# Reworked when and from which queue the second-phase loads and the scratch clears are issued: FFN weights and residual `x` in pieces paced by the aggregation, and the zero fill of `xslot`/`yslot` moved to SP with a new zero source

A Trainium2 kernel in raw Bass, reviewed for correctness before it was run.

## The reference

~~~python
import numpy as np
import jax
import jax.numpy as jnp
def _softmax(x, axis=-1):
    return jax.nn.softmax(x, axis=axis)
def _gelu(x):
    return jax.nn.gelu(x, approximate=True)
def _silu(x):
    return jax.nn.silu(x)
def _sigmoid(x):
    return jax.nn.sigmoid(x)
def _layernorm(x, axis=-1, eps=1e-05):
    m = jnp.mean(x, axis=axis, keepdims=True)
    v = jnp.var(x, axis=axis, keepdims=True)
    return (x - m) / jnp.sqrt(v + eps)
def _scatter_add(tgt, idx, src, axis=0):
    return tgt.at[idx].add(src)
def _segment_sum(src, seg, n):
    return jax.ops.segment_sum(src, seg, n)
kernel_name = 'mk_gnn_ffn_d1_gnn_r8_ee07f5'
def setup_inputs(seed: int=0):
    np.random.seed(seed)
    _w = jnp.asarray
    def _rec_inputs():
        import jax
        import jax.numpy as jnp
        _gk = jax.random.key(seed)
        x = -0.0002117 + 1 * jax.random.normal(jax.random.fold_in(_gk, 1), (1250, 512), jnp.float32)
        src = jax.random.randint(jax.random.fold_in(_gk, 2), (20000,), 0, 1250, jnp.int32)
        dst = jax.random.randint(jax.random.fold_in(_gk, 3), (20000,), 0, 1250, jnp.int32)
        _o = jnp.argsort(dst, stable=True)
        src = src[_o]
        dst = dst[_o]
        edge_type_4 = jax.random.randint(jax.random.fold_in(_gk, 12), (20000,), 0, 4, jnp.int32)
        edge_weight = jax.random.uniform(jax.random.fold_in(_gk, 13), (20000,), jnp.float32, 0.0, 0.999995)
        return (x, src, dst, edge_type_4, edge_weight)
    x, src, dst, edge_type_4, edge_weight = _rec_inputs()
    def _L0_gnn_setup():
        import jax, jax.numpy as jnp
        import numpy as np
        DIM = 512
        NUM_REL = 4
        N_NODES = 6250
        N_EDGES = 20000
        def _layer_norm(x, g, b, eps=1e-05):
            mu = jnp.mean(x, axis=-1, keepdims=True)
            var = jnp.mean((x - mu) ** 2, axis=-1, keepdims=True)
            return (x - mu) * jax.lax.rsqrt(var + eps) * g + b
        key = jax.random.key(seed)
        ks = jax.random.split(key, 16)
        s = 1.0 / np.sqrt(DIM)
        inp = {'x': jax.random.normal(ks[0], (N_NODES, DIM), jnp.float32), 'edge_index': jax.random.randint(ks[1], (2, N_EDGES), 0, N_NODES, jnp.int32), 'edge_type': jax.random.randint(ks[2], (N_EDGES,), 0, NUM_REL, jnp.int32), 'edge_weight': jax.random.uniform(ks[3], (N_EDGES,), jnp.float32), 'W_self': jax.random.uniform(ks[4], (DIM, DIM), jnp.float32, -s, s), 'b_self': jnp.zeros((DIM,), jnp.float32), 'W_rel': jax.random.uniform(ks[5], (NUM_REL, DIM, DIM), jnp.float32, -s, s), 'b_rel': jnp.zeros((NUM_REL, DIM), jnp.float32), 'ln1_g': jnp.ones((DIM,), jnp.float32), 'ln1_b': jnp.zeros((DIM,), jnp.float32), 'ln2_g': jnp.ones((DIM,), jnp.float32), 'ln2_b': jnp.zeros((DIM,), jnp.float32), 'W_ffn1': jax.random.uniform(ks[6], (DIM, 2 * DIM), jnp.float32, -s, s), 'b_ffn1': jnp.zeros((2 * DIM,), jnp.float32), 'W_ffn2': jax.random.uniform(ks[7], (2 * DIM, DIM), jnp.float32, -1.0 / np.sqrt(2 * DIM), 1.0 / np.sqrt(2 * DIM)), 'b_ffn2': jnp.zeros((DIM,), jnp.float32)}
        return inp
    _L0_gnn_all = _L0_gnn_setup()
    _L0_gnn_in = {k: v for k, v in _L0_gnn_all.items() if k in ('W_self', 'b_self', 'W_rel', 'b_rel', 'ln1_g', 'ln1_b', 'ln2_g', 'ln2_b', 'W_ffn1', 'b_ffn1', 'W_ffn2', 'b_ffn2')}
    del _L0_gnn_all
    def _L0_ffn_setup():
        import jax, jax.numpy as jnp
        import numpy as np
        from jax import lax
        N_EXPERTS = 16
        TOP_K = 2
        D_MODEL = 512
        D_FF = 256
        key = jax.random.key(seed)
        ks = jax.random.split(key, 7)
        s_in = 1.0 / np.sqrt(D_MODEL)
        s_ff = 1.0 / np.sqrt(D_FF)
        x = jax.random.normal(ks[0], (2, 256, D_MODEL), dtype=jnp.float32)
        router_w = jax.random.uniform(ks[1], (N_EXPERTS, D_MODEL), jnp.float32, -s_in, s_in)
        router_b = jax.random.uniform(ks[2], (N_EXPERTS,), jnp.float32, -s_in, s_in)
        w1 = jax.random.uniform(ks[3], (N_EXPERTS, D_FF, D_MODEL), jnp.float32, -s_in, s_in)
        b1 = jax.random.uniform(ks[4], (N_EXPERTS, D_FF), jnp.float32, -s_in, s_in)
        w2 = jax.random.uniform(ks[5], (N_EXPERTS, D_MODEL, D_FF), jnp.float32, -s_ff, s_ff)
        b2 = jax.random.uniform(ks[6], (N_EXPERTS, D_MODEL), jnp.float32, -s_ff, s_ff)
        return {'x': x, 'router_w': router_w, 'router_b': router_b, 'w1': w1, 'b1': b1, 'w2': w2, 'b2': b2}
    _L0_ffn_all = _L0_ffn_setup()
    _L0_ffn_in = {k: v for k, v in _L0_ffn_all.items() if k in ('router_w', 'router_b', 'w1', 'b1', 'w2', 'b2')}
    del _L0_ffn_all
    return {'x': x, 'src': src, 'dst': dst, 'edge_type_4': edge_type_4, 'edge_weight': edge_weight, 'L0_gnn_W_self': _L0_gnn_in['W_self'], 'L0_gnn_b_self': _L0_gnn_in['b_self'], 'L0_gnn_W_rel': _L0_gnn_in['W_rel'], 'L0_gnn_b_rel': _L0_gnn_in['b_rel'], 'L0_gnn_ln1_g': _L0_gnn_in['ln1_g'], 'L0_gnn_ln1_b': _L0_gnn_in['ln1_b'], 'L0_gnn_ln2_g': _L0_gnn_in['ln2_g'], 'L0_gnn_ln2_b': _L0_gnn_in['ln2_b'], 'L0_gnn_W_ffn1': _L0_gnn_in['W_ffn1'], 'L0_gnn_b_ffn1': _L0_gnn_in['b_ffn1'], 'L0_gnn_W_ffn2': _L0_gnn_in['W_ffn2'], 'L0_gnn_b_ffn2': _L0_gnn_in['b_ffn2'], 'L0_ffn_router_w': _L0_ffn_in['router_w'], 'L0_ffn_router_b': _L0_ffn_in['router_b'], 'L0_ffn_w1': _L0_ffn_in['w1'], 'L0_ffn_b1': _L0_ffn_in['b1'], 'L0_ffn_w2': _L0_ffn_in['w2'], 'L0_ffn_b2': _L0_ffn_in['b2']}
def reference(x, src, dst, edge_type_4, edge_weight, L0_gnn_W_self, L0_gnn_b_self, L0_gnn_W_rel, L0_gnn_b_rel, L0_gnn_ln1_g, L0_gnn_ln1_b, L0_gnn_ln2_g, L0_gnn_ln2_b, L0_gnn_W_ffn1, L0_gnn_b_ffn1, L0_gnn_W_ffn2, L0_gnn_b_ffn2, L0_ffn_router_w, L0_ffn_router_b, L0_ffn_w1, L0_ffn_b1, L0_ffn_w2, L0_ffn_b2):
    import jax
    import jax.numpy as jnp
    def _L0_gnn_ref(x, edge_index, edge_type, edge_weight, W_self, b_self, W_rel, b_rel, ln1_g, ln1_b, ln2_g, ln2_b, W_ffn1, b_ffn1, W_ffn2, b_ffn2):
        import jax, jax.numpy as jnp
        import numpy as np
        DIM = 512
        NUM_REL = 4
        N_NODES = 6250
        N_EDGES = 20000
        def _layer_norm(x, g, b, eps=1e-05):
            mu = jnp.mean(x, axis=-1, keepdims=True)
            var = jnp.mean((x - mu) ** 2, axis=-1, keepdims=True)
            return (x - mu) * jax.lax.rsqrt(var + eps) * g + b
        n = x.shape[0]
        src, dst = (edge_index[0], edge_index[1])
        xs = x[src]
        total_msg = jnp.zeros_like(xs)
        for r in range(NUM_REL):
            w_r = jnp.where(edge_type == r, edge_weight, 0.0)
            total_msg = total_msg + (xs @ W_rel[r] + b_rel[r]) * w_r[:, None]
        agg = jax.ops.segment_sum(total_msg, dst, num_segments=n)
        deg = jax.ops.segment_sum(edge_weight, dst, num_segments=n)
        agg = agg / jnp.maximum(deg, 1.0)[:, None]
        h = x @ W_self + b_self + agg
        x1 = _layer_norm(x + h, ln1_g, ln1_b)
        ffn = jax.nn.gelu(x1 @ W_ffn1 + b_ffn1, approximate=False) @ W_ffn2 + b_ffn2
        out = _layer_norm(x1 + ffn, ln2_g, ln2_b)
        return out
    def _L0_ffn_ref(x, router_w, router_b, w1, b1, w2, b2):
        import jax, jax.numpy as jnp
        import numpy as np
        from jax import lax
        N_EXPERTS = 16
        TOP_K = 2
        D_MODEL = 512
        D_FF = 256
        B, S, D = x.shape
        xt = x.reshape(-1, D)
        logits = xt @ router_w.T + router_b
        probs = jax.nn.softmax(logits, axis=-1)
        topk_p, topk_i = lax.top_k(probs, TOP_K)
        onehot = jax.nn.one_hot(topk_i, N_EXPERTS, dtype=probs.dtype)
        gates = jnp.sum(onehot * topk_p[..., None], axis=1)
        def expert_step(acc, packed):
            w1e, b1e, w2e, b2e, ge = packed
            h = jax.nn.gelu(xt @ w1e.T + b1e, approximate=False)
            y = h @ w2e.T + b2e
            return (acc + y * ge[:, None], None)
        out, _ = lax.scan(expert_step, jnp.zeros_like(xt), (w1, b1, w2, b2, gates.T))
        return out.reshape(B, S, D)
    edge_index = jnp.stack([src, dst])
    x = x + _L0_gnn_ref(_layernorm(x, axis=-1), edge_index, edge_type_4, edge_weight, L0_gnn_W_self, L0_gnn_b_self, L0_gnn_W_rel, L0_gnn_b_rel, L0_gnn_ln1_g, L0_gnn_ln1_b, L0_gnn_ln2_g, L0_gnn_ln2_b, L0_gnn_W_ffn1, L0_gnn_b_ffn1, L0_gnn_W_ffn2, L0_gnn_b_ffn2)
    x = x + _L0_ffn_ref(_layernorm(x, axis=-1)[None], L0_ffn_router_w, L0_ffn_router_b, L0_ffn_w1, L0_ffn_b1, L0_ffn_w2, L0_ffn_b2)[0]
    return x
_drawn_inputs = setup_inputs
def setup_inputs(seed=0):
    import zlib
    import numpy as np
    out = dict(_drawn_inputs(seed))
    spreads = {'L0_gnn_b_self': (0.0, 0.1),
     'L0_gnn_b_rel': (0.0, 0.312),
     'L0_gnn_ln1_g': (1.0, 0.2),
     'L0_gnn_ln1_b': (0.0, 0.1),
     'L0_gnn_ln2_g': (1.0, 0.2),
     'L0_gnn_ln2_b': (0.0, 0.1),
     'L0_gnn_b_ffn1': (0.0, 0.434),
     'L0_gnn_b_ffn2': (0.0, 0.1)}
    factors = {'L0_ffn_router_w': 2.698, 'L0_ffn_router_b': 22.318, 'L0_ffn_b1': 26.468, 'L0_ffn_b2': 8.0}
    for name, (base, spread) in spreads.items():
        noise = np.random.default_rng([zlib.crc32(name.encode()), seed]).standard_normal(out[name].shape)
        drawn = base * np.exp(spread * noise) if base else spread * noise
        out[name] = jnp.asarray(drawn.astype(out[name].dtype))
    for name, factor in factors.items():
        out[name] = (out[name] * factor).astype(out[name].dtype)
    return out
~~~

## The kernel before

This version passed the check below.

Parts that the change does not touch are left out, as marked.

~~~python
from contextlib import ExitStack
import concourse.bass as bass
from concourse import mybir
F32 = mybir.dt.float32
F32R = mybir.dt.float32r
BF16 = mybir.dt.bfloat16
I32 = mybir.dt.int32
U32 = mybir.dt.uint32
ALU = mybir.AluOpType
ACT = mybir.ActivationFunctionType
AX = mybir.AxisListType
ds = bass.ds
P = 128
D = 512
KD = D // P
NODES = 1250
NT = -(-NODES // P)
NP = NT * P
EDGES = 20000
EC = -(-EDGES // P)
ECP = EC + 1
REL = 4
FF = 1024
KF = FF // P
EPS = 1e-5
GROUP = 4
RING = 3 * GROUP
FAST = -(-(EC + NT - 1) // RING)
ALL = -(-EC * NT // RING)
PAIRS = (ALL + 1) * RING
PIECE = PAIRS // 4
AW = D + 2
BLOCK_SHIFT = 7
EXPERTS = 16
EF = 256
KE = EF // P
SLOT_TILES = (2 * NP + EXPERTS * (P - 1)) // P
EW = KD * EF + KE * D + KE
MR = 5
USUAL = -(-2 * NP // P) + EXPERTS // 2
LOOPED = USUAL // MR
FREE = 5
# ... lines 43 to 71 left out
def program(nc, x, src, dst, typ, wgt, w_self, w_rel, vecs, w1, w2, bf1, rwT, rb, experts, eb2, out):
    ctx = ExitStack()
    with ctx:
        def sb(name, shape, dt=F32):
            return ctx.enter_context(nc.sbuf_tensor(name, shape, dt))
        def sem(name):
            return ctx.enter_context(nc.semaphore(name))
        msg = nc.dram_tensor("msg", (REL * NP, D), F32, kind="Internal").ap()
        xslot = nc.dram_tensor("xslot", (SLOT_TILES * P, D), F32, kind="Internal").ap()
        yslot = nc.dram_tensor("yslot", (SLOT_TILES * P, D), F32, kind="Internal").ap()
        def early(*tensors):
            with ExitStack() as early_ctx:
                return [early_ctx.enter_context(nc.sbuf_tensor(*a)) for a in tensors]
# ... lines 85 to 97 left out
        agg = sb("agg", [P, NT * AW])
        greg = sb("greg", [P, RING * D])
        xT_hi, = early(("xT_hi", [P, NT * D], F32R))
        treg = sb("treg", [P, NT * D + 5 * D])
        sel = sb("sel", [P, RING, P])
        src_i, dst_i, typ_i, blk_i = (sb(n, [P, ECP], I32) for n in ("src_i", "dst_i", "typ_i", "blk_i"))
        w_e = sb("w_e", [P, ECP])
        erow = sb("erow", [P, ECP])
        blk_f = sb("blk_f", [P, ECP])
        dstw = sb("dstw", [P, ECP, 2])
        dw = sb("dw", [P, RING, 2])
        row_i = sb("row_i", [P, RING], I32)
        lohi = sb("lohi", [P, 2, 2])
        npc = sb("npc", [P, 2])
# ... lines 112 to 123 left out
        sm = sb("sm", [P, 2, 8])
        bf1_s = sb("bf1_s", [P, KF])
        rw_s = sb("rw_s", [P, KD, EXPERTS])
        rb_s = sb("rb_s", [P, EXPERTS])
        lg = sb("lg", [P, NT, EXPERTS])
        eb2_s = sb("eb2_s", [EXPERTS, D])
        ps = ctx.enter_context(nc.psum_tensor("ps", [P, 8 * D], F32))
# ... lines 131 to 134 left out
        def bank(i, a=0, n=D):
            return ps[:, i * D + a:i * D + a + n]
        w1_v = wreg[:, 0:KD * FF].rearrange("p (k n) -> p k n", k=KD)
        w2_v = wreg[:, KD * FF:KD * FF + KF * D].rearrange("p (k n) -> p k n", k=KF)
        ew_v = wreg[:, 0:MR * EW].rearrange("p (u n) -> p u n", u=MR)
        stage = treg[:, NT * D:].rearrange("p (u n) -> p u n", u=5)
        gath = greg[:, :].rearrange("p (u n) -> p u n", u=RING)
        HB = PAIRS // 2
        def bfrow(i):
            return greg[:, i * HB:(i + 1) * HB].bitcast(BF16)
        le_end = [bfrow(0), bfrow(1)]
        in_blk = [bfrow(2), bfrow(3)]
        le_beg = [bfrow(4), bfrow(5)]
        h1 = greg[:, 0:2 * D].rearrange("p (s n) -> p s n", s=2)
        x1 = greg[:, 2 * D:4 * D].rearrange("p (s n) -> p s n", s=2)
        hT = greg[:, 6 * D:10 * D].rearrange("p (k n) -> p k n", k=KF)
        tmp = greg[:, 10 * D:12 * D].rearrange("p (s n) -> p s n", s=2)
        x1T = treg[:, 0:2 * D].rearrange("p (k s n) -> p k s n", k=KD, s=2)
        xm = treg[:, 2 * D:4 * D].rearrange("p (s n) -> p s n", s=2)
        xmT = treg[:, 4 * D:6 * D].rearrange("p (s k n) -> p s k n", s=2, k=KD)
        y1 = treg[:, 6 * D:8 * D].rearrange("p (s n) -> p s n", s=2)
        R = NT * EXPERTS
        xs = greg[:, 0:MR * D].rearrange("p (u n) -> p u n", u=MR)
        ys = greg[:, MR * D:2 * MR * D].rearrange("p (u n) -> p u n", u=MR)
        SCR = (0, 1, 2, 0, 1)
        xsT = treg[:, 0:3 * D].rearrange("p (s k n) -> p s k n", s=3, k=KD)
        ehT = treg[:, 3 * D:3 * D + 3 * EF].rearrange("p (s k n) -> p s k n", s=3, k=KE)
        yg = greg[:, 0:8 * D].rearrange("p (u c n) -> p u c n", u=4, c=2)
        rt = treg[:, 12 * D:15 * D]
        def rslot(i, n=R):
            return rt[:, i * R:i * R + n].rearrange("p (t e) -> p t e", e=EXPERTS) if n == R else rt[:, i * R:i * R + n]
        e1 = rslot(0)
        e2 = rslot(1)
        rank = rslot(2)
        prod = rslot(3)
        probs = rslot(4)
        oh_bf = rt[:, 5 * R:5 * R + R // 2].bitcast(BF16)
# ... lines 172 to 179 left out
        cnt_i = sb("cnt_i", [P, EXPERTS], I32)
        tcmp = treg[0:1, 8 * D:8 * D + (SLOT_TILES + 1) * EXPERTS].rearrange("p (t e) -> p t e", e=EXPERTS)
        texp_f = sb("texp_f", [1, SLOT_TILES + 1])
        texp = sb("texp", [1, SLOT_TILES + 1], I32)
        gT = agg[0:EXPERTS, 0:NT * P].rearrange("p (t n) -> p t n", t=NT)
        s_x = sem("x_in")
        s_edge = sem("edges_in")
        s_vec = sem("vecs_in")
# ... lines 188 to 196 left out
        s_off = sem("pair_offsets")
        s_pool = sem("pool_step")
        s_mask = sem("step_masks")
        s_tabp = sem("table_piece")
        s_tabc = sem("table_copied")
        s_var = sem("variances")
        s_rs = sem("one_over_sigma")
        s_xn = sem("x_normed")
        s_xnT = sem("x_transposed")
        s_xhi = sem("x_transposed_high_part")
        s_xlo = sem("x_transposed_low_part")
        s_sb = sem("b_self_added")
        s_prod = sem("product_ready")
        s_evac = sem("product_taken")
        s_tab = [sem(f"msg_rows_out{u}") for u in range(5)]
        s_zero = sem("xslot_cleared")
        s_etab = sem("edge_table")
        s_idx = sem("step_indices")
        s_gath = [sem(f"gathered{u}") for u in range(RING)]
        s_sel = sem("one_hot_ready")
        s_mm = sem("step_product")
        s_sums = sem("sums_written")
        s_aggd = sem("aggregated")
        s_ffw = sem("ffn_weights_in")
        c_dve = sem("node_dve_step")
        c_var = sem("node_variance")
        c_rs = sem("node_one_over_sigma")
        c_pool = sem("node_pool_step")
        c_x1 = sem("x1_ready")
        c_x1T = sem("x1_transposed")
        c_x1Tc = sem("x1_transposed_in_sbuf")
# ... lines 228 to 254 left out
        e_h = sem("expert_hidden_product")
        e_g = sem("expert_hidden_gelu")
        e_y = sem("expert_product")
        e_yt = sem("expert_product_taken")
        e_out = [sem(f"slot_rows_out{u}") for u in range(MR)]
        f_g = [sem(f"results_gathered{u}") for u in range(4)]
        f_dve = sem("combine_step")
        f_done = sem("tile_combined")
        f_out = sem("out_written")
        def load_product_weights(eng, i):
            w = w_rel[i] if i < REL else w_self
            eng.dma_start(w_in[:, :].rearrange("p (k n) -> p k n", k=KD),
                          w.rearrange("(k p) n -> p k n", p=P)).then_inc(s_win, 16)
        def tiles_used(eng):
            return eng.value_load(npair[0:1, 1:2], min_val=1, max_val=SLOT_TILES)
        msg_t = msg.rearrange("(r t p) d -> (r t) p d", r=REL, p=P)
        xslot_t = xslot.rearrange("(t p) d -> t p d", p=P)
        yslot_t = yslot.rearrange("(t p) d -> t p d", p=P)
        block = ctx.enter_context(nc.Block())
        @block.sync
        def _(sp):
            sp.dma_start(x_res[:, :, :], x.rearrange("(t p) d -> p t d", p=P)).then_inc(s_x, 16)
            load_product_weights(sp, 0)
            with sp.Fori(0, REL) as r:
                for t in range(NT):
                    sp.wait_ge(s_evac, r * NT + (FREE + t + 1))
                    sp.dma_start(msg_t[ds(r * NT + t, 1), :, :].rearrange("a p d -> (a p) d"),
                                 stage[:, t % 5, :]).then_inc(s_tab[t % 5], 16)
            sp.wait_ge(s_prod, NT * (REL + 1))
            sp.dma_start(x_res[:, :, :], x.rearrange("(t p) d -> p t d", p=P)).then_inc(s_x, 16)
            sp.dma_start(w1_v, w1.rearrange("(k p) n -> p k n", p=P)).then_inc(s_ffw, 16)
            sp.dma_start(w2_v, w2.rearrange("(k p) n -> p k n", p=P)).then_inc(s_ffw, 16)
            sp.wait_ge(c_f, NT)
            sp.wait_ge(d_tab, 1)
            def load_w(t, u):
                e = sp.value_load(texp[0:1, ds(t, 1)], min_val=0, max_val=EXPERTS - 1)
                sp.dma_start(ew_v[:, u, :], flat_rows(experts[ds(e, 1), :, :])).then_inc(e_w[u], 16)
            def load_x(t, u):
                sp.dma_start(xs[:, u, :], flat_rows(xslot_t[ds(t, 1), :, :])).then_inc(e_x[u], 16)
            def store(t, u):
                sp.wait_ge(e_yt, t + 1)
                sp.dma_start(flat_rows(yslot_t[ds(t, 1), :, :]), ys[:, u, :]).then_inc(e_out[u], 16)
            for u in range(MR):
                load_w(u, u)
            sp.wait_ge(d_sc, 16 * 2 * NT)
            for u in range(MR):
                load_x(u, u)
            with sp.Fori(0, LOOPED - 1) as it:
                for u in range(MR):
                    store(it * MR + u, u)
                    load_w(it * MR + (u + MR), u)
                    load_x(it * MR + (u + MR), u)
            def rest(first, end):
                for t in range(first, end):
                    store(t, t % MR)
                    if t + MR < end:
                        load_w(t + MR, t % MR)
                        load_x(t + MR, t % MR)
            rest((LOOPED - 1) * MR, USUAL)
            with sp.If(tiles_used(sp) > USUAL):
                for t in range(USUAL, min(USUAL + MR, SLOT_TILES)):
                    load_w(t, t % MR)
                    load_x(t, t % MR)
                rest(USUAL, SLOT_TILES)
            for t in range(NT):
                sp.wait_ge(f_done, t + 1)
                sp.dma_start(out.rearrange("(t p) d -> t p d", p=P)[t], x_res[:, t, :]).then_inc(f_out, 16)
            sp.wait_ge(f_out, 16 * NT)
        @block.gpsimd
        def _(pool):
            own = Steps(s_pool)
            nc.gpsimd.iota(num[:, :], pattern=[[1, PAIRS]], base=0, channel_multiplier=0,
                           allow_small_or_imprecise_dtypes=True).then_inc(s_cst, 1)
            nc.gpsimd.memset(mhalf[:, :], -0.5).then_inc(s_cst, 1)
            nc.gpsimd.memset(sm[:, 0, 7:8], 0.0).then_inc(s_evac, FREE)
            own.did(nc.gpsimd.memset(ident[:, :], 0.0))
            own.did(nc.gpsimd.memset(tri_incl[:, :], 0.0))
            own.did(nc.gpsimd.memset(tri_bf[:, :], 0.0))
            nc.gpsimd.memset(ones[:, :], 1.0).then_inc(s_cst, 1)
            nc.gpsimd.memset(ones_bf[:, :], 1.0).then_inc(s_cst, 1)
            pool.wait_ge(s_pool, own.now())
            nc.gpsimd.affine_select(out=ident[:, :], in_=ident[:, :], compare_op=ALU.not_equal, fill=1.0,
                                    base=0, pattern=[[-1, P]], channel_multiplier=1).then_inc(s_cst, 1)
            nc.gpsimd.affine_select(out=tri_incl[:, :], in_=tri_incl[:, :], compare_op=ALU.is_gt, fill=1.0,
                                    base=0, pattern=[[-1, P]], channel_multiplier=1).then_inc(s_cst, 1)
            nc.gpsimd.affine_select(out=tri_bf[:, :], in_=tri_bf[:, :], compare_op=ALU.is_ge, fill=1.0,
                                    base=0, pattern=[[-1, P]], channel_multiplier=1).then_inc(s_cst, 1)
            for u in range(GROUP):
                n = NT * AW // GROUP
                nc.gpsimd.memset(agg[:, u * n:(u + 1) * n], 0.0).then_inc(s_sums, 1)
            pool.wait_ge(s_cst, 2)
            pool.wait_ge(s_var, 1)
            nc.gpsimd.tensor_tensor(rs[:, :], var[:, :], mhalf[:, :], ALU.pow).then_inc(s_rs, 1)
            pool.wait_ge(s_off, 1)
            for h, n in ((0, P), (1, EC - P)):
                own.did(nc.gpsimd.tensor_scalar(le_end[h][0:n, :], num[0:n, :], s_end[0:n, h:h + 1], None, ALU.is_ge))
                own.did(nc.gpsimd.tensor_scalar(le_beg[h][0:n, :], num[0:n, :], s_beg[0:n, h:h + 1], None, ALU.is_ge))
            pool.wait_ge(s_pool, own.now())
            for h, n in ((0, P), (1, EC - P)):
                own.did(nc.gpsimd.tensor_tensor(le_beg[h][0:n, :], le_beg[h][0:n, :], le_end[h][0:n, :], ALU.subtract))
                own.did(nc.gpsimd.tensor_scalar(in_blk[h][0:n, :], num[0:n, :], a_off[0:n, h:h + 1], None, ALU.add))
            pool.wait_ge(s_pool, own.now())
            for h, n in ((0, P), (1, EC - P)):
                nc.gpsimd.tensor_tensor(in_blk[h][0:n, :], in_blk[h][0:n, :], le_beg[h][0:n, :],
                                        ALU.mult).then_inc(s_mask, 1)
            pool.wait_ge(s_vec, 16)
            for t in range(NT):
                pool.wait_ge(s_xnT, t + 1)
                nc.gpsimd.tensor_tensor(work[:, t, :], work[:, t, :], vec[:, V_SELF, :], ALU.add).then_inc(s_sb, 1)
            for u in range(5):
                pool.wait_ge(s_tab[u], 16 * REL * NT // 5)
            pool.wait_ge(s_idx, 1)
            pool.wait_ge(s_tabc, 8)
            next_group = Turn(pool, s_idx, 2, 1)
            def gathers(it0, it1):
                with pool.Fori(it0, it1) as it:
                    for g in range(3):
                        for u in range(g * GROUP, (g + 1) * GROUP):
                            nc.gpsimd.indirect_dma_start(
                                gath[:, u, :], None, msg,
                                bass.IndirectOffsetOnAxis(ap=row_i[:, u:u + 1], axis=0)).then_inc(s_gath[u], 16)
                        next_group.wait()
            gathers(0, FAST)
            n = pool.value_load(npair[0:1, 0:1], min_val=1, max_val=EC * NT)
            with pool.If(n > FAST * RING):
                gathers(FAST, ALL)
            cp = Steps(c_pool)
            def power(s):
                pool.wait_ge(c_var, cp.now() + 1)
                cp.n += 1
                nc.gpsimd.tensor_tensor(sm[:, s, 3:4], sm[:, s, 2:3], mhalf[:, 0:1], ALU.pow).then_inc(c_rs, 1)
            x1_there = Turn(pool, c_x1, 1, 1)
            def first_norm(it):
                for s in range(2):
                    power(s)
                for s in range(2):
                    x1_there.wait()
                    t = it * 2 + s
                    nc.gpsimd.tensor_tensor(flat(work[:, ds(t, 1), :]), x1[:, s, :], vec[:, V_F2, :],
                                            ALU.add).then_inc(c_x1b, 1)
            def other_norms():
                for _ in range(2):
# ... lines 397 to 399 left out
            first_norm(1)
            with pool.Fori(0, NT // 2 - 2) as it:
                cp.loop(it, 6)
                other_norms()
# ... lines 404 to 406 left out
            other_norms()
            pool.wait_ge(d_pos, 1)
            pool.wait_ge(s_zero, 32)
            for t in range(NT):
                for c in range(2):
                    nc.gpsimd.indirect_dma_start(
                        xslot, bass.IndirectOffsetOnAxis(ap=pos_i[:, 2 * t + c:2 * t + c + 1], axis=0),
                        work[:, t, :], None).then_inc(d_sc, 16)
            for t in range(USUAL - MR, USUAL):
                pool.wait_ge(e_out[t % MR], 16 * (t // MR + 1))
            with pool.If(tiles_used(pool) > USUAL):
                for t in range(SLOT_TILES - MR, SLOT_TILES):
                    pool.wait_ge(e_out[t % MR], 16 * (t // MR + 1))
            for t in range(NT):
                if t >= 4:
                    pool.wait_ge(f_done, t - 3)
                for c in range(2):
                    nc.gpsimd.indirect_dma_start(
                        yg[:, t % 4, c, :], None, yslot,
                        bass.IndirectOffsetOnAxis(ap=pos_i[:, 2 * t + c:2 * t + c + 1], axis=0)).then_inc(f_g[t % 4], 16)
        @block.scalar
        def _(act):
            for a, b in ((dst_i, dst), (src_i, src), (typ_i, typ), (w_e, wgt)):
                act.dma_start(a[:, :], b).then_inc(s_edge, 16)
            act.wait_ge(s_x, 16)
            act.dma_start(vec[:, :, :], vecs.rearrange("v d -> (v d)").partition_broadcast(P)
                          .rearrange("p (v d) -> p v d", v=NV)).then_inc(s_vec, 16)
            act.dma_start(bf1_s[:, :], bf1).then_inc(s_ffw, 16)
            act.dma_start(rw_s[:, :, :], rwT.rearrange("(k p) e -> p k e", p=P)).then_inc(s_ffw, 16)
            act.dma_start(rb_s[:, :], rb.partition_broadcast(P)).then_inc(s_ffw, 16)
            act.dma_start(eb2_s[:, :], eb2).then_inc(s_ffw, 16)
            act.wait_ge(s_win, 16)
            nc.scalar.copy(w_hi[:, 0, :], w_in[:, :]).then_inc(s_whi, 1)
            for t in range(NT):
                act.wait_ge(s_xnT, t + 1)
                nc.scalar.copy(xT_hi[:, t * D:(t + 1) * D], bank(5 + t % 3)).then_inc(s_xhi, 1)
            act.wait_ge(s_sums, GROUP)
            act.dma_start(xslot.rearrange("(t p) d -> p t d", p=P),
                          agg[:, 0:D].unsqueeze(1).to_broadcast([P, SLOT_TILES, D])).then_inc(s_zero, 16)
            act.dma_start(yslot[USUAL * P:, :].rearrange("(t p) d -> p t d", p=P),
                          agg[:, 0:D].unsqueeze(1).to_broadcast([P, SLOT_TILES - USUAL, D])).then_inc(s_zero, 16)
            for i in range(1, REL + 1):
                act.wait_ge(s_wlo, i)
                load_product_weights(act, i)
                act.wait_ge(s_win, 16 * (i + 1))
                if i >= 2:
                    act.wait_ge(s_prod, (i - 1) * NT)
                nc.scalar.copy(w_hi[:, i % 2, :], w_in[:, :]).then_inc(s_whi, 1)
            for q in range(8):
                act.wait_ge(s_tabp, q + 1)
                tab, p0 = (ctab, 0) if q < 4 else (btab, 32)
                nc.scalar.copy(tab[:, (q % 4) * PIECE:(q % 4 + 1) * PIECE],
                               ps[p0:p0 + 1, (5 + q % 2) * D:(5 + q % 2) * D + PIECE])\
                    .then_inc(s_tabc, 1)
            act.wait_ge(s_tabc, 8)
            act.wait_ge(s_etab, 3)
# ... lines 463 to 465 left out
            def chunks_from(i):
                return several(nc, mybir.EngineType.Activation, ctab[:, ds(i, RING)], EC)
            cs = chunks_from(0)
            for g in range(3):
                for u in range(GROUP):
                    last = lay_out(cs[g * GROUP + u], g * GROUP + u)
                last.then_inc(s_idx, 1)
            group_added = Turn(act, s_sums, 2 * GROUP, GROUP)
            def indices(it0, it1):
                with act.Fori(it0, it1) as it:
                    cs = chunks_from((it + 1) * RING)
                    for g in range(3):
                        group_added.wait()
                        for u in range(GROUP):
                            last = lay_out(cs[g * GROUP + u], g * GROUP + u)
                        last.then_inc(s_idx, 1)
            indices(0, FAST)
            n = act.value_load(npair[0:1, 0:1], min_val=1, max_val=EC * NT)
            with act.If(n > FAST * RING):
                indices(FAST, ALL)
            act.wait_ge(s_ffw, 16 * 6)
            act.wait_ge(s_aggd, 1)
            def copy_x1T(it):
                for s in range(2):
                    act.wait_ge(c_x1T, it * 2 + (s + 1))
                    nc.scalar.copy(x1T[:, :, s, :], bank(s).rearrange("p (k n) -> p k n", k=KD)).then_inc(c_x1Tc, 1)
            def hidden(it):
                if not isinstance(it, int) or it > 0:
                    act.wait_ge(c_f, it * 2)
                for f in range(KF):
                    act.wait_ge(c_h, it * KF + (f + 1))
                    nc.scalar.activation(hT[:, f, :], bank(4 + f % 4, 0, 2 * P), ACT.Gelu,
                                         bias=bf1_s[:, f:f + 1]).then_inc(c_g, 1)
            def copy_xmT(it):
                for s in range(2):
                    act.wait_ge(c_xmT, it * 2 + (s + 1))
# ... lines 502 to 532 left out
            with act.Fori(0, LOOPED) as it:
                for u in range(MR):
                    expert(it * MR + u, u)
            for t in range(LOOPED * MR, USUAL):
                expert(t, t % MR)
            with act.If(tiles_used(act) > USUAL):
                for t in range(USUAL, SLOT_TILES):
                    expert(t, t % MR)
        @block.tensor
        def _(pe):
# ... lines 543 to 555 left out
            for t in range(NT):
# ... lines 557 to 559 left out
                if t >= 3:
                    pe.wait_ge(s_xlo, t - 2)
                for k in range(KD):
                    tr = nc.tensor.transpose(bank(5 + t % 3, k * P, P), work[:, t, k * P:(k + 1) * P], ident[:, :])
                tr.then_inc(s_xnT, 1)
            def product(i, t, done):
                pe.wait_ge(s_evac, done + 1)
                for k in range(KD):
                    at = slice(t * D + k * P, t * D + (k + 1) * P)
                    wk = slice(k * D, (k + 1) * D)
                    nc.tensor.matmul(bank(t % 5), xT_hi[:, at], w_hi[:, i, wk], start=(k == 0), stop=False)
                    nc.tensor.matmul(bank(t % 5), xT_hi[:, at], w_lo[:, i, wk], start=False, stop=False)
                    mm = nc.tensor.matmul(bank(t % 5), xT_lo[:, at], w_hi[:, i, wk], start=False, stop=(k == KD - 1))
                mm.then_inc(s_prod, 1)
            pe.wait_ge(s_xlo, NT)
# ... lines 575 to 594 left out
            def sums(it0, it1):
                with pe.Fori(it0, it1) as it:
                    for u in range(RING):
                        pe.wait_ge(s_gath[u], it * 16 + 16)
                        pe.wait_ge(s_sel, it * RING + (u + 1))
                        pe.wait_ge(s_sums, it * RING + (u + 1))
                        b = 2 * (u % GROUP)
                        nc.tensor.matmul(bank(b), sel[:, u, :], gath[:, u, :], start=True, stop=True)
                        nc.tensor.matmul(bank(b + 1, 0, 1), sel[:, u, :], ones[:, 0:1], start=True, stop=True)\
                            .then_inc(s_mm, 1)
            sums(0, FAST)
            n = pe.value_load(npair[0:1, 0:1], min_val=1, max_val=EC * NT)
            with pe.If(n > FAST * RING):
                sums(FAST, ALL)
            pe.wait_ge(s_aggd, 1)
            pe.wait_ge(s_ffw, 16 * 6)
            def turn_x1(it):
                for s in range(2):
                    pe.wait_ge(c_x1, it * 2 + (s + 1))
                    for k in range(KD):
                        tr = nc.tensor.transpose(bank(s, k * P, P), x1[:, s, k * P:(k + 1) * P], ident[:, :])
                    tr.then_inc(c_x1T, 1)
            def ffn(it, first=False):
                for f in range(KF):
                    if f == 0:
                        pe.wait_ge(c_x1Tc, it * 2 + 2)
                    if not first or f >= 4:
                        pe.wait_ge(c_g, it * KF + (f - 3))
                    for k in range(KD):
                        mm = nc.tensor.matmul(bank(4 + f % 4, 0, 2 * P), w1_v[:, k, f * P:(f + 1) * P],
                                              x1T[:, k, :, :].rearrange("p s n -> p (s n)"),
                                              start=(k == 0), stop=(k == KD - 1))
                    mm.then_inc(c_h, 1)
                for s in range(2):
                    if not first:
                        pe.wait_ge(c_ft, it * 2 + (s - 1))
                    for f in range(KF):
                        if s == 0:
                            pe.wait_ge(c_g, it * KF + (f + 1))
                        mm = nc.tensor.matmul(bank(2 + s), hT[:, f, s * P:(s + 1) * P], w2_v[:, f, :],
                                              start=(f == 0), stop=(f == KF - 1))
                    mm.then_inc(c_f, 1)
            def turn_xm(it):
                for s in range(2):
                    pe.wait_ge(c_xm, it * 2 + (s + 1))
                    for k in range(KD):
                        tr = nc.tensor.transpose(bank(4 + s, k * P, P), xm[:, s, k * P:(k + 1) * P], ident[:, :])
                    tr.then_inc(c_xmT, 1)
            def logits(it):
                for s in range(2):
                    pe.wait_ge(c_xmTc, it * 2 + (s + 1))
                    for k in range(KD):
                        mm = nc.tensor.matmul(bank(6 + s, 0, EXPERTS), xmT[:, s, k, :], rw_s[:, k, :],
                                              start=(k == 0), stop=(k == KD - 1))
                    mm.then_inc(c_lg, 1)
                pe.wait_ge(c_lgt, it * 2 + 2)
# ... lines 651 to 726 left out
        def _(dve):
# ... lines 728 to 740 left out
            for h, n in ((0, P), (1, EC - P)):
                blkT = ps[0:n, 7 * D + h * P:7 * D + (h + 1) * P]
                own.did(v.tensor_reduce(lohi[0:n, h, 0:1], blkT, AX.X, ALU.min))
                own.did(v.tensor_reduce(lohi[0:n, h, 1:2], blkT, AX.X, ALU.max))
            sync(own)
            for h, n in ((0, P), (1, EC - P)):
                v.scalar_tensor_tensor(out=npc[0:n, h:h + 1], in0=lohi[0:n, h, 1:2], scalar=1.0,
                                       in1=lohi[0:n, h, 0:1], op0=ALU.add, op1=ALU.subtract).then_inc(s_npc, 1)
            dve.wait_ge(s_x, 16)
            for t in range(NT):
                own.did(v.bn_stats(st[:, t, :], x_res[:, t, :]))
            sync(own)
            for t in range(NT):
# ... lines 754 to 770 left out
            for t in range(NT):
                v.tensor_scalar(work[:, t, :], x_res[:, t, :], mv[:, t, 0:1], rs[:, t:t + 1],
                                ALU.subtract, ALU.mult).then_inc(s_xn, 1)
            def low_part(i, nth):
# ... lines 775 to 784 left out
                for i in range(2):
                    low_part(1 - i, r2 * 2 + (i + 2))
                    for t in range(NT):
                        dve.wait_ge(s_prod, r2 * (2 * NT) + (i * NT + t + 1))
                        if t >= 5:
                            dve.wait_ge(s_tab[t - 5], r2 * 64 + (i * 32 + 16))
                        v.tensor_tensor(stage[:, t % 5, :], bank(t % 5), flat(vec[:, ds(r2 * 2 + (i + V_REL), 1), :]),
                                        ALU.add).then_inc(s_evac, 1)
                    for u in range(5):
                        dve.wait_ge(s_tab[u], r2 * 64 + (i * 32 + 32))
            for t in range(NT):
                dve.wait_ge(s_sb, t + 1)
                dve.wait_ge(s_prod, REL * NT + t + 1)
                v.tensor_tensor(work[:, t, :], work[:, t, :], bank(t % 5), ALU.add).then_inc(s_evac, 1)
            dve.wait_ge(s_tabc, 8)
            dve.wait_ge(s_zero, 32)
            dve.wait_ge(s_cst, 1)
            def tiles_of(first, n):
                return several(nc, mybir.EngineType.DVE, btab[:, ds(first, n)], NT - 1)
            def one_hot(bs, g, nth):
                dve.wait_ge(s_idx, nth)
                for u in range(GROUP):
                    i = g * GROUP + u
                    v.tensor_scalar(sel[:, i, :], num[:, ds(bs[u] * P, P)], dw[:, i, 0:1], dw[:, i, 1:2],
                                    ALU.is_equal, ALU.mult).then_inc(s_sel, 1)
            def add(bs, it, g):
                for u in range(GROUP):
                    i = g * GROUP + u
                    dve.wait_ge(s_mm, it * RING + (i + 1))
                    dve.wait_ge(s_sums, it * RING + (i + GROUP))
                    sums = agg[:, ds(bs[u] * AW, D + 1)]
                    v.tensor_tensor(sums, sums, ps[:, 2 * u * D:2 * u * D + D + 1], ALU.add).then_inc(s_sums, 1)
            one_hot(tiles_of(0, GROUP), 0, 1)
            def aggregate(it0, it1):
                with dve.Fori(it0, it1) as it:
                    tiles = tiles_of(it * RING, RING + GROUP)
                    for g in range(3):
                        one_hot(tiles[(g + 1) * GROUP:(g + 2) * GROUP], (g + 1) % 3, it * 3 + (g + 2))
                        add(tiles[g * GROUP:(g + 1) * GROUP], it, g)
            aggregate(0, FAST)
            n = dve.value_load(npair[0:1, 0:1], min_val=1, max_val=EC * NT)
            with dve.If(n > FAST * RING):
                aggregate(FAST, ALL)
            v.tensor_copy(sm[:, 0, 0:1], ones[:, 0:1]).then_inc(s_aggd, 1)
            dve.wait_ge(s_aggd, 1)
            dve.wait_ge(s_x, 32)
            cs = Steps(c_dve)
            rsn = Steps(c_rs)
            def stats(t, s):
                cs.did(v.bn_stats(st[:, s, :], t))
            def norm_stats(srcs):
                for s in range(2):
                    cs.did(v.bn_stats(st[:, s, :], srcs[s]))
                sync(cs)
                cs.did(v.memset(sm[:, 0, 4:5], 0.0))
                for s in range(2):
                    cs.did(v.bn_aggr(mv[:, s, :], st[:, s, :]))
                sync(cs)
                for s in range(2):
                    v.tensor_scalar(sm[:, s, 2:3], mv[:, s, 1:2], EPS, None, ALU.add).then_inc(c_var, 1)
            def scaled(srcs, gain):
# ... lines 846 to 851 left out
            def first_norm(it):
                for s in range(2):
                    t = it * 2 + s
                    cs.did(v.tensor_scalar(sm[:, s, 0:1], agg[:, ds(t * AW + D, 1)], 1.0, None, ALU.max))
                sync(cs)
                for s in range(2):
                    cs.did(v.reciprocal(sm[:, s, 1:2], sm[:, s, 0:1]))
                sync(cs)
                for s in range(2):
                    t = it * 2 + s
                    cs.did(v.scalar_tensor_tensor(out=h1[:, s, :], in0=agg[:, ds(t * AW, D)], scalar=sm[:, s, 1:2],
                                                  in1=flat(work[:, ds(t, 1), :]), op0=ALU.mult, op1=ALU.add))
                sync(cs)
# ... lines 865 to 957 left out
            did(v.tensor_reduce(texp_f[:, :], tcmp[:, :, :], AX.X, ALU.add))
            v.tensor_scalar(texp[:, :], texp_f[:, :], float(EXPERTS - 1), None, ALU.min).then_inc(d_tab, 1)
            did(v.tensor_tensor(row16[:, 2, :], row16[:, 1, :], row16[:, 0, :], ALU.subtract))
            rd.did(v.tensor_scalar(row16[:, 3, :], row16[:, 2, :], float(P), None, ALU.mult))
# ... lines 962 to 967 left out
            for t in range(NT):
                dve.wait_ge(d_b2, t + 1)
                v.tensor_tensor(x_res[:, t, :], x_res[:, t, :], bank(4 + t % 4), ALU.add).then_inc(d_b2t, 1)
            def take(t, u):
                dve.wait_ge(e_y, t + 1)
# ... lines 973 to 987 left out
            for t in range(NT):
                dve.wait_ge(f_g[t % 4], 32 * (t // 4 + 1))
                v.scalar_tensor_tensor(out=x_res[:, t, :], in0=yg[:, t % 4, 0, :], scalar=m8[:, t, 0:1],
                                       in1=x_res[:, t, :], op0=ALU.mult, op1=ALU.add).then_inc(f_dve, 1)
                dve.wait_ge(f_dve, t + 1)
                v.scalar_tensor_tensor(out=x_res[:, t, :], in0=yg[:, t % 4, 1, :], scalar=m8[:, t, 1:2],
                                       in1=x_res[:, t, :], op0=ALU.mult, op1=ALU.add).then_inc(f_done, 1)
def kernel(**inputs):
    import numpy as np
# ... lines 997 to 1020 left out
    args = [nc.dram_tensor(n, v.shape, mybir.dt.from_np(v.dtype), kind="ExternalInput").ap() for n, v in arrays.items()]
    out = nc.dram_tensor("out", (NP, D), F32, kind="ExternalOutput").ap()
# ... lines 1023 to 1026 left out
~~~

## The change

The zero fill of `xslot` and `yslot` and the bulk loads of the FFN weights and residual rows compete with the more urgent DMA traffic of the product and aggregation phases. The change cuts the loads into 13 pieces and issues one per aggregation trip, paced by `s_sums`. The zero fill moves behind them on SP and reads a block of `sel` that GpSimd clears once the aggregation is over. ACT is relieved of the clears, and DVE waits directly for the cleared `agg` instead of for the zero-fill DMAs.

~~~diff
--- before.py
+++ after.py
@@ -152,8 +152,9 @@
         x1T = treg[:, 0:2 * D].rearrange("p (k s n) -> p k s n", k=KD, s=2)
         xm = treg[:, 2 * D:4 * D].rearrange("p (s n) -> p s n", s=2)
         xmT = treg[:, 4 * D:6 * D].rearrange("p (s k n) -> p s k n", s=2, k=KD)
         y1 = treg[:, 6 * D:8 * D].rearrange("p (s n) -> p s n", s=2)
+        zeros = sel[:, 0:D // P, :].rearrange("p k n -> p (k n)")
         R = NT * EXPERTS
         xs = greg[:, 0:MR * D].rearrange("p (u n) -> p u n", u=MR)
         ys = greg[:, MR * D:2 * MR * D].rearrange("p (u n) -> p u n", u=MR)
         SCR = (0, 1, 2, 0, 1)
@@ -208,8 +209,9 @@
         s_sb = sem("b_self_added")
         s_prod = sem("product_ready")
         s_evac = sem("product_taken")
         s_tab = [sem(f"msg_rows_out{u}") for u in range(5)]
+        s_zeros = sem("zeros_ready")
         s_zero = sem("xslot_cleared")
         s_etab = sem("edge_table")
         s_idx = sem("step_indices")
         s_gath = [sem(f"gathered{u}") for u in range(RING)]
@@ -266,8 +268,9 @@
             eng.dma_start(w_in[:, :].rearrange("p (k n) -> p k n", k=KD),
                           w.rearrange("(k p) n -> p k n", p=P)).then_inc(s_win, 16)
         def tiles_used(eng):
             return eng.value_load(npair[0:1, 1:2], min_val=1, max_val=SLOT_TILES)
+        FFN_LOADS = 4 + KD + KF // 2
         msg_t = msg.rearrange("(r t p) d -> (r t) p d", r=REL, p=P)
         xslot_t = xslot.rearrange("(t p) d -> t p d", p=P)
         yslot_t = yslot.rearrange("(t p) d -> t p d", p=P)
         block = ctx.enter_context(nc.Block())
@@ -280,11 +283,21 @@
                     sp.wait_ge(s_evac, r * NT + (FREE + t + 1))
                     sp.dma_start(msg_t[ds(r * NT + t, 1), :, :].rearrange("a p d -> (a p) d"),
                                  stage[:, t % 5, :]).then_inc(s_tab[t % 5], 16)
             sp.wait_ge(s_prod, NT * (REL + 1))
-            sp.dma_start(x_res[:, :, :], x.rearrange("(t p) d -> p t d", p=P)).then_inc(s_x, 16)
-            sp.dma_start(w1_v, w1.rearrange("(k p) n -> p k n", p=P)).then_inc(s_ffw, 16)
-            sp.dma_start(w2_v, w2.rearrange("(k p) n -> p k n", p=P)).then_inc(s_ffw, 16)
+            pieces = [(w1_v[:, k, :], w1[k * P:(k + 1) * P, :], s_ffw) for k in range(KD)]
+            pieces += [(w2_v[:, k:k + 2, :], w2[k * P:(k + 2) * P, :].rearrange("(k p) n -> p k n", p=P), s_ffw)
+                       for k in range(0, KF, 2)]
+            pieces += [(x_res[:, t:t + 2, :], x[t * P:(t + 2) * P, :].rearrange("(t p) d -> p t d", p=P), s_x)
+                       for t in range(0, NT, 2)]
+            for i, (to, of, landed) in enumerate(pieces):
+                sp.wait_ge(s_sums, GROUP + min(i + 1, FAST) * RING)
+                sp.dma_start(to, of).then_inc(landed, 16)
+            sp.wait_ge(s_zeros, 1)
+            for rows in (xslot, yslot[USUAL * P:, :]):
+                n = rows.shape[0] // P
+                sp.dma_start(rows.rearrange("(t p) d -> p t d", p=P),
+                             zeros.unsqueeze(1).to_broadcast([P, n, D])).then_inc(s_zero, 16)
             sp.wait_ge(c_f, NT)
             sp.wait_ge(d_tab, 1)
             def load_w(t, u):
                 e = sp.value_load(texp[0:1, ds(t, 1)], min_val=0, max_val=EXPERTS - 1)
@@ -377,8 +390,10 @@
             gathers(0, FAST)
             n = pool.value_load(npair[0:1, 0:1], min_val=1, max_val=EC * NT)
             with pool.If(n > FAST * RING):
                 gathers(FAST, ALL)
+            pool.wait_ge(s_aggd, 1)
+            nc.gpsimd.memset(zeros, 0.0).then_inc(s_zeros, 1)
             cp = Steps(c_pool)
             def power(s):
                 pool.wait_ge(c_var, cp.now() + 1)
                 cp.n += 1
@@ -439,13 +454,8 @@
             nc.scalar.copy(w_hi[:, 0, :], w_in[:, :]).then_inc(s_whi, 1)
             for t in range(NT):
                 act.wait_ge(s_xnT, t + 1)
                 nc.scalar.copy(xT_hi[:, t * D:(t + 1) * D], bank(5 + t % 3)).then_inc(s_xhi, 1)
-            act.wait_ge(s_sums, GROUP)
-            act.dma_start(xslot.rearrange("(t p) d -> p t d", p=P),
-                          agg[:, 0:D].unsqueeze(1).to_broadcast([P, SLOT_TILES, D])).then_inc(s_zero, 16)
-            act.dma_start(yslot[USUAL * P:, :].rearrange("(t p) d -> p t d", p=P),
-                          agg[:, 0:D].unsqueeze(1).to_broadcast([P, SLOT_TILES - USUAL, D])).then_inc(s_zero, 16)
             for i in range(1, REL + 1):
                 act.wait_ge(s_wlo, i)
                 load_product_weights(act, i)
                 act.wait_ge(s_win, 16 * (i + 1))
@@ -482,9 +492,9 @@
             indices(0, FAST)
             n = act.value_load(npair[0:1, 0:1], min_val=1, max_val=EC * NT)
             with act.If(n > FAST * RING):
                 indices(FAST, ALL)
-            act.wait_ge(s_ffw, 16 * 6)
+            act.wait_ge(s_ffw, FFN_LOADS * 16)
             act.wait_ge(s_aggd, 1)
             def copy_x1T(it):
                 for s in range(2):
                     act.wait_ge(c_x1T, it * 2 + (s + 1))
@@ -606,9 +616,9 @@
             n = pe.value_load(npair[0:1, 0:1], min_val=1, max_val=EC * NT)
             with pe.If(n > FAST * RING):
                 sums(FAST, ALL)
             pe.wait_ge(s_aggd, 1)
-            pe.wait_ge(s_ffw, 16 * 6)
+            pe.wait_ge(s_ffw, FFN_LOADS * 16)
             def turn_x1(it):
                 for s in range(2):
                     pe.wait_ge(c_x1, it * 2 + (s + 1))
                     for k in range(KD):
@@ -796,9 +806,9 @@
                 dve.wait_ge(s_sb, t + 1)
                 dve.wait_ge(s_prod, REL * NT + t + 1)
                 v.tensor_tensor(work[:, t, :], work[:, t, :], bank(t % 5), ALU.add).then_inc(s_evac, 1)
             dve.wait_ge(s_tabc, 8)
-            dve.wait_ge(s_zero, 32)
+            dve.wait_ge(s_sums, GROUP)
             dve.wait_ge(s_cst, 1)
             def tiles_of(first, n):
                 return several(nc, mybir.EngineType.DVE, btab[:, ds(first, n)], NT - 1)
             def one_hot(bs, g, nth):
@@ -826,9 +836,9 @@
             with dve.If(n > FAST * RING):
                 aggregate(FAST, ALL)
             v.tensor_copy(sm[:, 0, 0:1], ones[:, 0:1]).then_inc(s_aggd, 1)
             dve.wait_ge(s_aggd, 1)
-            dve.wait_ge(s_x, 32)
+            dve.wait_ge(s_x, 16 * (1 + NT // 2))
             cs = Steps(c_dve)
             rsn = Steps(c_rs)
             def stats(t, s):
                 cs.did(v.bn_stats(st[:, s, :], t))
~~~

## The check

The check is the build for the chip, then a run in the instruction-level simulator with its race detector on. The run must end, and the outputs must be finite and agree with the reference within bounds. The ways it can end:

A. it passes
B. a data race: two accesses to the same memory (SBUF, PSUM or DRAM) that nothing orders, a PSUM bank conflict among them
C. a semaphore race: a wait that different increments can meet, or an increment or clear that is not ordered with a wait and can change what the wait sees
D. deadlock or hang: instructions wait on each other for ever, whether the build finds the cycle, the simulator stops, or the run times out
E. NaN or inf turns up in an output or on the way
F. wrong values: finite, but they differ from the reference by more than the check allows
G. a read of memory that was never written or still holds another tile's data, or an access out of bounds
H. the build refuses the kernel: no space, an operand or instruction that the hardware rules do not allow, or a check of the builder such as low-precision accumulation
I. the chip stops the program with an error

## The review, before the run

Sizes: NT = 10, KD = 4, KF = 8, RING = 12, GROUP = 4, FAST = ceil(166/12) = 14, USUAL = 28, SLOT_TILES = 35.

**Pacing on `s_sums`.** GpSimd's four `agg` memsets give 4, and each DVE `add` gives 1, so 14 unconditional trips end at 172. There are 4 + 4 + 5 = 13 pieces. SP waits for 16, 28, ..., 160, all reached in the fast path. The aggregation needs GpSimd, ACT, PE and DVE but nothing from SP after the `msg` stores, so no cycle arises.

**Load counts.** `s_ffw` gets 4 from ACT (`bf1`, `rwT`, `rb`, `eb2`) and 8 from SP. `FFN_LOADS = 4 + KD + KF // 2` = 12, so both waits ask for the full 192. `s_x` gets 16 + 5·16 = 96, and DVE waits for `16 * (1 + NT // 2)` = 96. Both are totals, so no partial mix of DMAs can meet them. The early `s_x` waits for 16 precede the products, and the new `x` pieces follow `s_prod` = 50.

**Destinations.** `x_res` and the weight area were already overwritten after `sp.wait_ge(s_prod, NT * (REL + 1))`. That wait stays and the loads only move later, so earlier users remain ordered. The slices match: `w1_v[:, k, :]` takes [128, 1024], `w2_v[:, k:k+2, :]` takes [128, 2, 512], and `x_res[:, t:t+2, :]` covers all ten tiles.

**DVE without `s_zero`.** The old wait ensured that `agg` was clear and no longer being read by the zero DMAs. Those DMAs no longer read `agg`, and `dve.wait_ge(s_sums, GROUP)` covers the memsets. Ordering after ACT's earlier work survives through `dve.wait_ge(s_tabc, 8)`. ACT's removed `s_sums` wait guarded only its own reads of `agg`.

**`zeros` inside `sel`, the least trusted place.** It covers slots 0–3, one contiguous 512-float run per partition.
- DVE's last write there is the look-ahead `one_hot` of group 0 in trip 13, which PE never consumes.
- It precedes the final adds and the `tensor_copy` that raises `s_aggd`. `first_norm` already relies on that same signal for the last adds into `agg`.
- PE's last reads of those slots raise `s_mm`, which DVE waits for before `s_aggd`.
- GpSimd waits `s_aggd`, clears, and raises `s_zeros`. SP waits for that before reading.
- The slow branch also ends before `s_aggd`.
- No visible later line writes `sel`. A later use in omitted code would be the main danger.

**Scratch DRAM.** The two clears add 32 to `s_zero`. GpSimd still waits for 32 before scattering into `xslot`. SP reads `xslot` after `d_sc`, which follows that wait. SP's stores into `yslot` tiles from 28 on need `e_yt`, hence `xs` loads, hence `d_sc`, so they follow the clear too. Stores below tile 28 touch other rows. The Trainium skill's DMA page says that sharing a queue does not order two DMAs. Here the semaphore chain does it.

**Deadlock.** DVE finishes the aggregation, then needs `s_x`. SP supplies it without waiting for anything later than 160 sums. GpSimd needs only `s_aggd` for its memset, then serves `power`. SP's wait for `s_zeros` sits before `c_f`, and GpSimd reaches the memset independently of the FFN. `d_pos` then `s_zero` depends on SP clears already issued.

**Build rules.** The broadcast source has the same form as the former `agg[:, 0:D].unsqueeze(1)`. The large clear has 128·35 = 4480 rows, about 280 descriptors per engine, far below the 65,535 that the DMA page allows. One semaphore is added and no SBUF.

**Numerics and PSUM.** No arithmetic or bank use changes. All 512 columns of `zeros` are written before the DMA, so no unwritten bytes spread.

Remaining doubt: an omitted line still waiting for an old total such as `16 * 6`, or another use of `sel`.

A 0.88, B 0.04, C 0.02, D 0.02, E 0.005, F 0.01, G 0.01, H 0.01, I 0.005

Forecast: A.

## The result

The version passed the check.

## Which parts matter

Each of these was run through the same check:

- the change without its part at lines 284 to 381 (from `sp.dma_start(x_res[:, :, :], x.rearrange("(t p) d -> p t d", p=P)).the`) of the kernel before: deadlocked ("DeadlockException: Deadlock detected! / simulate(): machine quiescent with 19 timeline(s) still parked — deadlock: /   core 0 I-158: parked on SemWait { wait: SyncWait { sync_type: semaphore, id: 162, ant_name: Some("ffn_product"), wait_mode: sem_ge_imm, wait_value: Some(10), wait_reg: None }, receive_overhead_ns: 0 }")
- the change without its part at lines 443 to 447 (from `act.wait_ge(s_sums, GROUP)`) of the kernel before: failed with a data race ("RaceCondition: Single-core race (core 0) / WRITE(xslot) without proper synchronization with prior op WRITE(xslot) that updates xslot_cleared to 48, but this WRITE only waited on xslot_cleared >= 32. Both are SDMA packets (numbered per (queue, engine) ring, over the whole run, in the order their producers registered them): prior is packets on HWDGE queue of SP (qSPDynamicHW) engines 0,1,2,3,4,5,6,7,8,9,10,11,12,13,14,15 (#55 on engine 0); current is packet #168 on SWDGE queue 0 (qPoolDynamic) engine 0: different DMA queues, and nothing but a waited semaph")
- the change without its part at lines 486 to 610 (from `act.wait_ge(s_ffw, 16 * 6)`) of the kernel before: failed with a semaphore race ("SemaphoreRace: PE (I-2743) waits for semaphore $151 ffn_weights_in >= 96, which can be met by SP (I-155) (incremented it to 80), SP (I-157) (incremented it to 96) and also by SP (I-167) (incremented it to 176), SP (I-169) (incremented it to 192): on hardware the wait may pass after either.")

## Why

Every printed wait that needs the moved or multiplied increments asks for the full total; the early waits for 16 on `s_x` need the first load alone. The moved loads and clears also sit behind signals that do not depend on their own completion.

**Weight loads, `s_ffw`.** ACT gives 4 increments of 16. The SP pieces give KD = 4 for `w1` and KF // 2 = 4 for `w2`. `FFN_LOADS = 4 + KD + KF // 2` is 12, so ACT and PE wait for 192 of 192. The run that kept `16 * 6` on those two waits failed with a semaphore race. PE's wait for 96 "can be met by SP (I-155) (incremented it to 80), SP (I-157) (incremented it to 96)" and also by the increments to 176 and 192. A partial count cannot tell which pieces have landed.

**Zero fill, `s_zero`.** The two SP clears give exactly the 32 that `pool.wait_ge(s_zero, 32)` asks for before the scatter into `xslot`. When ACT's old clears were left in, the total became 64. The detector then found a scatter into `xslot` that "only waited on xslot_cleared >= 32", unordered after an SP clear that brings the count to 48. With the wait left at 32, moving the producer requires deleting the old one.

**SP and GpSimd parts together.** Without the span from line 284 to line 381, the old loads give `s_ffw` only 96 and `s_x` only 32, and nothing raises `s_zero`. The new waits ask for 192, 96 and 32.

The tool reports a deadlock and prints a wait on `ffn_product` for 10, which fits `sp.wait_ge(c_f, NT)`. On SP that wait stands after the loads. On PE, the wait for 192 stands before the `mm.then_inc(c_f, 1)` in `ffn`. SP therefore waits for PE, and PE waits for increments that nobody makes. PE's side of this is derived from the counts, since the message shows only one of 19 parked timelines.

**Pacing.** `agg` starts `s_sums` at 4 and each trip adds 12. The 13 pieces wait for 16 up to 160, and the 14 fast trips reach 172. The aggregation needs nothing from these loads, so they cannot block it. `sp.wait_ge(s_prod, NT * (REL + 1))` still precedes the overwrite of the destinations.

**DVE's start.** `dve.wait_ge(s_sums, GROUP)` replaces the wait for `s_zero`. Dropping the old wait is necessary. On DVE the old wait stood before the aggregation, and the `s_aggd` increment stands after it. The clears now follow `s_zeros`, which follows `s_aggd`. Keeping the old wait would make DVE wait for SP, SP for GpSimd and GpSimd for DVE (not run).

**`zeros` in `sel`.** The last DVE write to slots 0–3 is the look-ahead `one_hot` in the last aggregation trip that runs. It stands before that trip's last adds and before the `tensor_copy` that raises `s_aggd`. PE's reads raise `s_mm`, for which DVE waits in `add`. GpSimd clears only after `pool.wait_ge(s_aggd, 1)`, and SP reads only after `sp.wait_ge(s_zeros, 1)`. Dropping either wait would leave the memset unordered against DVE or against the DMA (not run).

**Residual, `s_x`.** 16 · (1 + 5) = 96 is the full total. A leftover 32 would be a partial count of the pieces (not run).

The evidence does not settle whether the new order saves time. No run isolates the `s_x`, `s_aggd`, `s_zeros` or DVE wait.

## On a chip

The pass does not show whether the pacing relieves the DMA engines on a chip, and no time is shown for either version. On DMA completion, the Trainium skill's page "DMA: Bandwidth & Descriptors" says that only the full increment means all data has landed; the code's waits for 192, 96 and 32 are full totals, so that rule is met. That the reuse of `sel` behind `s_aggd` holds on a chip rests on the code and the simulator pass alone; no chip run is shown.

## The review in hindsight

The forecast was right. The deciding step was counting every changed semaphore to its total: "`FFN_LOADS = 4 + KD + KF // 2` = 12, so both waits ask for the full 192", 96 for `s_x`, and 32 for `s_zero`. The runs with a part left out fail at just such counts: 96 against 192, and 32 against 64. The review also traced the reuse of `sel` through the look-ahead `one_hot` to `s_aggd`, which is the right chain.

Two places are thinner than they should be. On DVE the review says what the old wait ensured and that it is no longer needed. It does not say that keeping it would have closed a cycle through `s_aggd` and `s_zeros`; code order alone shows this.

The deadlock paragraph says the scatter "depends on SP clears already issued". Nothing shows that they are already issued by then. What holds is that SP reaches the clears after its waits on `s_evac`, `s_prod`, `s_sums` and `s_zeros`, none of which needs the scatter.

## What to carry to other kernels

When one load is cut into pieces, recount every wait on its semaphore, and where a wait needs all the pieces ask for the full total. The run that kept the old value of 96 was a semaphore race, because different pieces could meet it. When a DMA moves to another queue, delete the old copy and check that the consumer's wait equals the new sum; a leftover producer let the scatter pass while a clear was still unordered. Producers and raised waits must change together, or the waits ask for increments that never come.
